# A change to a kernel

A Trainium2 kernel in raw Bass. Each change is traced through the code before it is run; then its result is given, and at the end why.

## The inputs

From the reference program:

~~~python
kernel_name = 'mk_macaron_d1_jaxref_r8_cd50b3'
~~~

The reference program's inputs, by name, type and shape:

~~~text
L0_attn_x: float32 [8, 512, 128]
L0_attn_time_mix_k: float32 [1, 1, 128]
L0_attn_time_mix_v: float32 [1, 1, 128]
L0_attn_time_mix_r: float32 [1, 1, 128]
L0_attn_time_decay: float32 [128]
L0_attn_time_first: float32 [128]
L0_attn_Wk: float32 [128, 128]
L0_attn_Wv: float32 [128, 128]
L0_attn_Wr: float32 [128, 128]
L0_attn_Wo: float32 [128, 128]
L0_ffn_gate_w: float32 [128, 8]
L0_ffn_w1: float32 [8, 128, 512]
L0_ffn_w3: float32 [8, 128, 512]
L0_ffn_w2: float32 [8, 512, 128]
~~~

## The kernel

This version passes the check below. Parts that the changes do not touch are left out, as marked.

~~~python
from contextlib import ExitStack
import concourse.bass as bass
from concourse import mybir
ALU = mybir.AluOpType
ACT = mybir.ActivationFunctionType
AX = mybir.AxisListType
F32 = mybir.dt.float32
F16 = mybir.dt.float16
BF16 = mybir.dt.bfloat16
I32 = mybir.dt.int32
U8 = mybir.dt.uint8
P = 128
B, S, D = 8, 512, 128
E, F, TOPK = 8, 512, 2
FC = F // P
JU = S // P
UNITS = (3, 2, 3)
GROUPS = len(UNITS)
U0 = tuple(sum(UNITS[:g]) for g in range(GROUPS))
UG = max(UNITS)
JG = UG * JU
T = 256
TH = T // P
NT = tuple((u * S * TOPK + E * (T - 1)) // T for u in UNITS)
RUNS = 2 * GROUPS
START = tuple(sum(NT[q % GROUPS] for q in range(r)) for r in range(RUNS + 1))
TILES = START[RUNS]
HALVES = 2 * TILES
EPS = 1e-5
WS = 64.0
MAGIC = 0x5F3759DF
NEG = -1e30
BIG = 3e38
WRING = 2
SLOTS = 2
RING = 2 * SLOTS
LOOPED = 148
NORM = [("stats", 0), ("rsqrt", 1), ("norm", 2), ("hi", 3), ("lo", 4), ("turn", 4), ("xnT", 5), ("logits", 6),
        ("keep", 7)]
MIX = [("combine", 0), ("mstats", 1), ("mrsqrt", 2), ("mnorm", 3), ("hi_m", 4), ("lo_m", 5), ("turn_m", 6),
       ("xT", 7), ("pk", 8), ("k", 9), ("pv", 9), ("v", 10), ("pr", 10), ("peak", 10), ("gaps", 11), ("r", 11),
       ("exps", 12), ("exps2", 13), ("sum_a", 14), ("sum_b", 15), ("weigh", 16), ("total", 17), ("divide", 18),
       ("divide2", 19), ("att", 20), ("out", 21), ("add", 22)]
CHOOSE = [("pick", 0), ("pick2", 1), ("count", 2), ("place", 3), ("place2", 4), ("scatter", 5), ("tiles", 5)]
APART = (8, 12, 8)
HOLDS = [("turn", "A", "xnT"), ("turn_m", "A", "xT"), ("pv", "A", "v"), ("out", "A", "add"), ("count", "A", "place2"),
         ("logits", "B", "keep"), ("pk", "B", "k"), ("pr", "B", "r"), ("count", "B", "place"),
         ("stats", "stats", "lo"), ("mstats", "stats", "lo_m"),
         ("norm", "xn", "lo"), ("mnorm", "xn", "lo_m"), ("xnT", "xnT", "keep"), ("pick", "routing", "tiles"),
         ("peak", "gaps", "exps2"), ("exps", "exps", "total"), ("sum_a", "sums", "att")]
def make_plan():
    plan, taken = [], set()
    def put(steps, start, run, b):
        at = dict(steps)
        while True:
            holds = {(what, start + i) for step, what, until in HOLDS if step in at
                     for i in range(at[step], at[until])}
            if not holds & taken:
                break
            start += 1
        taken.update(holds)
        plan.extend((start + i, step, run, b) for step, i in steps)
        return start
    def route(run, starts, last_placed):
        for b, start in enumerate(starts):
            at = put(NORM, max(start, last_placed - 5), run, b)
        return put(CHOOSE, at + dict(NORM)["keep"] + 1, run, 0) + dict(CHOOSE)["place"]
    placed = -100
    for run in range(GROUPS):
        placed = route(run, [max(placed, -100 if run == 0 else 0) + 2 * b for b in range(UNITS[run])], placed)
        placed = max(placed, 0)
    free, starts = 0, {}
    def mix(g):
        nonlocal free
        stored = 2 * START[g + 1] + 2
        for b in range(UNITS[g]):
            plan.append((stored, "gather", g, b))
            starts[g, b] = put(MIX, max(stored + 3 + 4 * b, free), g, b)
            free = starts[g, b] + APART[g]
    def route_mixed(g):
        nonlocal placed
        placed = route(GROUPS + g, [starts[g, b] + len_mix for b in range(UNITS[g])], placed)
    len_mix = dict(MIX)["add"] + 1
    for part, g in ((mix, 0), (mix, 1), (route_mixed, 0), (route_mixed, 1), (mix, 2), (route_mixed, 2)):
        part(g)
    for g in range(GROUPS - 1):
        stored = 2 * START[GROUPS + g + 1] + 2
        for b in range(UNITS[g]):
            plan.append((stored, "gather", GROUPS + g, b))
            put([("combine", 0), ("write", 3)], stored + 3 + 4 * b, GROUPS + g, b)
    plan.sort(key=lambda p: (p[0], p[1] not in [until for _, _, until in HOLDS]))
    last = [(HALVES, step, RUNS - 1, b) for step in ("gather", "combine", "write") for b in range(UNITS[-1])]
    return plan + last
PLAN = make_plan()
def count(steps, upto):
    order = [p[1:] for p in PLAN if p[1] in steps]
    return order.index(upto) + 1
def wait(eng, sem, value):
    if not isinstance(value, int) or value > 0:
        eng.wait_ge(sem, value)
def in_order(eng, half, step, halves, before_halves=None):
    for _, name, run, b in (p for p in PLAN if p[0] < 0):
        step(name, run, b)
    if before_halves:
        before_halves()
    for n in range(LOOPED):
        half(n, n % RING)
        for _, name, run, b in (p for p in PLAN if p[0] == n):
            step(name, run, b)
    at = LOOPED
    stops = sorted({-(-p[0] // RING) * RING for p in PLAN if LOOPED <= p[0] < HALVES} | {halves})
    for stop in stops:
        if stop > at:
            with eng.Fori(at // RING, stop // RING) as i:
                for k in range(RING):
                    half(i * RING + k, k)
            at = stop
        for _, name, run, b in (p for p in PLAN if LOOPED <= p[0] < HALVES and -(-p[0] // RING) * RING == stop):
            step(name, run, b)
def last_steps(step):
    for _, name, run, b in (p for p in PLAN if p[0] == HALVES):
        step(name, run, b)
def macaron_kernel(nc, x, channel_vecs, att_w, gate, w1, w3, w2, out):
    with ExitStack() as ctx:
        def sb(name, shape, dt=F32):
            return ctx.enter_context(nc.sbuf_tensor(name, shape, dt))
        def ps(name, shape, dt=F32):
            return ctx.enter_context(nc.psum_tensor(name, shape, dt))
        def sem(name):
            return ctx.enter_context(nc.semaphore(name))
        rows_in = [nc.dram_tensor(f"rows_in{g}", (NT[g] * T, 2 * D), F16, kind="Internal").ap() for g in range(GROUPS)]
        rows_out = [nc.dram_tensor(f"rows_out{g}", (NT[g] * T, D), F32, kind="Internal").ap() for g in range(GROUPS)]
        xres = sb("xres", [P, B * JU, D])
        up_w = sb("up_w", [P, E, 4, F], F16)
        down_w = sb("down_w", [P, E, FC, D])
        stage_w = sb("stage_w", [P, 2, WRING, F])
        gate_w = sb("gate_w", [P, E])
        att_raw = sb("att_raw", [P, 4, D])
        qkv_f = sb("qkv_f", [P, 6, D])
        qkv_w = sb("qkv_w", [P, 6, 2, D], F16)
        vecs = sb("vecs", [P, 5])
        omix = sb("omix", [P, 3])
        wdec = sb("wdec", [P, 2])
        wfull = sb("wfull", [P, S])
        ident = sb("ident", [P, P])
        ident16 = sb("ident16", [P, P], F16)
        upper = sb("upper", [P, P], BF16)
        ones16 = sb("ones16", [P, P], BF16)
        zrow = sb("zrow", [P, 2 * D], F16)
        e_desc = sb("e_desc", [P, JG, E])
        t_iota = sb("t_iota", [P, max(NT), E])
        stats = sb("stats", [P, JU, 6])
        mv = sb("mv", [P, JU, 2])
        var = sb("var", [P, JU])
        bits = sb("bits", [P, JU], I32)
        rstd = sb("rstd", [P, JU])
        nwt = sb("nwt", [P, JU])
        xn = sb("xn", [P, 2, JU, D])
        parts = sb("parts", [P, B * JU, 2 * D], F16)
        xnT = sb("xnT", [P, S])
        logit = sb("logit", [P, JG, E])
        rt = [sb(f"rt{i}", [P, JG, E]) for i in range(3)]
        pick = [sb(f"pick{i}", [P, JG, E]) for i in range(2)]
        mx = [sb(f"mx{i}", [P, JG]) for i in range(2)]
        kx = sb("kx", [P, JG])
        chosen = sb("chosen", [P, JG, E], BF16)
        cnt = sb("cnt", [P, E * JG])
        run_s = sb("run_s", [P, E * JG])
        one_s = sb("one_s", [P, E * JG])
        ne = sb("ne", [P, 6, E])
        nei = sb("nei", [P, E], I32)
        tcmp = sb("tcmp", [P, max(NT), E])
        teid = sb("teid", [P, TILES + 1])
        slotf = sb("slotf", [P, 2, JG])
        slot = sb("slot", [P, 2, B * JU], I32)
        wts = sb("wts", [P, 2, B * JU])
        ed = sb("ed", [P, 2, JG])
# ... lines 178 to 184 left out
        xT = sb("xT", [P, 2, 2, S + 2], F16)
# ... lines 186 to 200 left out
        att = sb("att", [P, S])
# ... lines 202 to 204 left out
        py = ps("py", [P, TH, D])
# ... lines 206 to 209 left out
        s_stage = [sem(f"stage_in{i}") for i in range(WRING)]
# ... lines 211 to 215 left out
        s_uplo = sem("up_lo_made")
# ... lines 217 to 250 left out
        A_STEPS = ("turn", "turn_m", "pv", "out", "count")
        B_STEPS = ("logits", "pk", "pr", "count")
        NORMS = ("norm", "mnorm")
        SPLITS = {"norm": "hi", "mnorm": "hi_m"}
        def units(run, b):
            u = U0[run % GROUPS] + b
            return u, slice(u * JU, (u + 1) * JU)
        def tile_of(n, k):
            return (n - k) // 2 + k // 2, k // 2
        def xn_slot(name, run, b):
            return (count(NORMS, (name, run, b)) - 1) % 2
        @block.sync
        def _(sp):
            xv = x.rearrange("b (j p) d -> p (b j) d", p=P)
            ov = out.rearrange("b (j p) d -> p (b j) d", p=P)
            for u in range(UNITS[0]):
                sp.dma_start(xres[:, u * JU:(u + 1) * JU, :], xv[:, u * JU:(u + 1) * JU, :]).then_inc(s_x[0], 16)
            sp.dma_start(gate_w[:], gate).then_inc(s_small, 16)
            sp.dma_start(vecs[:], channel_vecs).then_inc(s_small, 16)
            sp.dma_start(att_raw[:], att_w).then_inc(s_small, 16)
            def fill(g):
                sp.dma_start(rows_in[g].rearrange("(p r) c -> p r c", p=P),
                             zrow[:, None, :].to_broadcast([P, NT[g] * TH, 2 * D])).then_inc(s_fill[g], 16)
            sp.wait_ge(s_zrow, 1)
            fill(0)
            with sp.Fori(0, E // WRING) as i:
                for k in range(WRING):
                    sp.wait_ge(s_uplo, i * WRING + k + 1)
                    for n, a in enumerate((w1, w3)):
                        sp.dma_start(stage_w[:, n, k, :], a[bass.ds(i * WRING + k, 1), :, :].rearrange(
                            "e d f -> d (e f)")).then_inc(s_stage[k], 16)
            sp.dma_start(down_w[:], w2.rearrange("e (c p) d -> p e c d", p=P)).then_inc(s_w2, 16)
            for g in range(1, GROUPS):
                js = slice(U0[g] * JU, (U0[g] + UNITS[g]) * JU)
                sp.dma_start(xres[:, js, :], xv[:, js, :]).then_inc(s_x[g], 16)
                fill(g)
            def rows(tensors, t):
                run = max(r for r in range(RUNS) if START[r] <= t)
                i = t - START[run]
                return tensors[run % GROUPS][i * T:(i + 1) * T, :].rearrange("(h p) c -> p h c", p=P)
            def load(t):
                if t in START:
                    run = START.index(t)
                    sp.wait_ge(s_scat[run % GROUPS], 16 * TOPK * JU * UNITS[run % GROUPS] * (run // GROUPS + 1))
                wait(sp, s_turn, t - SLOTS + 1)
                sp.dma_start(rin[:, t % SLOTS, :, :], rows(rows_in, t)).then_inc(s_rin[t % SLOTS], 16)
            def store(t):
                sp.wait_ge(s_yrow, t + 1)
                sp.dma_start(rows(rows_out, t), yrow[:, t % SLOTS, :, :]).then_inc(s_yst[t % SLOTS], 16)
            def step(name, run, b):
                if name == "write":
                    u, js = units(run, b)
                    sp.wait_ge(s_comb, count(("combine",), ("combine", run, b)))
                    sp.dma_start(ov[:, js, :], xres[:, js, :]).then_inc(s_out, 16)
            for t in range(SLOTS):
                load(t)
            for t in range(TILES + 1):
                if t + SLOTS < TILES:
# ... lines 309 to 311 left out
                for _, name, run, b in (p for p in PLAN if p[0] in (2 * t, 2 * t + 1)):
                    step(name, run, b)
            sp.wait_ge(s_out, 16 * B)
        @block.gpsimd
        def _(pool):
# ... lines 317 to 324 left out
            pool.tensor_copy(ident16[:], ident[:]).then_inc(s_const, 1)
            pool.iota(e_desc[:], [[0, JG], [-1, E]], E, 0, allow_small_or_imprecise_dtypes=True).then_inc(s_const, 1)
            pool.iota(t_iota[:], [[1, max(NT)], [0, E]], 0, 0, allow_small_or_imprecise_dtypes=True).then_inc(s_const, 1)
            for _, name, run, b in PLAN:
                g = run % GROUPS
                if name == "scatter":
                    pool.wait_ge(s_slots, run + 1)
                    pool.wait_ge(s_lo, max(count(("lo", "lo_m"), ("lo", run, i)) for i in range(UNITS[g])))
                    if run < GROUPS:
                        pool.wait_ge(s_fill[g], 16)
                    for j in range(U0[g] * JU, (U0[g] + UNITS[g]) * JU):
                        for c in range(TOPK):
                            pool.indirect_dma_start(
                                rows_in[g][:], bass.IndirectOffsetOnAxis(ap=slot[:, c, j:j + 1], axis=0),
                                parts[:, j, :], None).then_inc(s_scat[g], 16)
                if name == "gather":
                    if b == 0:
                        for k in range(SLOTS):
                            pool.wait_ge(s_yst[k], 16 * len(range(k, START[run + 1], SLOTS)))
                    before = [p[1:] for p in PLAN if p[1] == "gather" and p[3] == b]
                    if before.index((name, run, b)):
                        _, last_run, _ = before[before.index((name, run, b)) - 1]
                        pool.wait_ge(s_comb, count(("combine",), ("combine", last_run, b)))
                    for j in range(JU):
                        for c in range(TOPK):
# ... lines 350 to 354 left out
        def _(act):
            act.wait_ge(s_small, 16 * 3)
            act.activation(wdec[:, 0:1], vecs[:, 3:4], ACT.Exp).then_inc(s_wexp, 1)
            def split_weights():
                with act.Fori(0, E // WRING) as i:
                    for k in range(WRING):
                        act.wait_ge(s_stage[k], 32 * i + 32)
                        act.activation(up_w[:, bass.ds(i * WRING + k, 1), 0::2, :].rearrange("p e a f -> p (e a) f"),
                                       stage_w[:, :, k, :], ACT.Copy, scale=WS).then_inc(s_uphi, 1)
                act.wait_ge(s_qf, 1)
                act.activation(qkv_w[:, :, 0, :], qkv_f[:], ACT.Copy, scale=WS).then_inc(s_qhi, 1)
            def copy_T(t, slot, halves_done=0):
                act.wait_ge(s_turn, t + 1)
                wait(act, s_up, halves_done)
                act.activation(rT[:, slot, :, :], pT[:], ACT.Copy).then_inc(s_rT, 1)
            def copy_y(t, slot, rounds):
                act.wait_ge(s_y, 2 * t + 2)
                wait(act, s_yst[slot], 16 * rounds)
                act.activation(yrow[:, slot, :, :], py[:], ACT.Copy).then_inc(s_yrow, 1)
            def half(n, k):
                t, slot = tile_of(n, k)
                if k % 2 == 0 and not (isinstance(n, int) and n == HALVES - 2):
                    copy_T(t + 1, (slot + 1) % SLOTS, n)
                act.wait_ge(s_up, n + 1)
                act.activation(sil[:, k % 2, :], pa[k % 2][:], ACT.Silu, scale=1.0 / WS).then_inc(s_sil, 1)
                if k % 2 and not (isinstance(n, int) and n == 1):
                    copy_y(t - 1, (slot - 1) % SLOTS, (n - k - (RING if k == 1 else 0)) // RING)
            def step(name, run, b):
                u, js = units(run, b)
                me = (name, run, b)
                if name in ("hi", "hi_m"):
                    src = ("norm" if name == "hi" else "mnorm", run, b)
                    act.wait_ge(s_xn, count(NORMS, src))
                    act.activation(parts[:, js, 0:D], xn[:, xn_slot(*src), :, :], ACT.Copy).then_inc(s_hi, 1)
                if name == "xnT":
                    act.wait_ge(s_afull, count(A_STEPS, ("turn", run, b)))
                    wait(act, s_bfull, count(("xnT",), me) and last_logits(run, b))
                    act.activation(xnT[:], bkA[:], ACT.Copy).then_inc(s_aread, 1)
                if name == "keep":
                    act.wait_ge(s_bfull, count(B_STEPS, ("logits", run, b)))
# ... lines 395 to 405 left out
                if name == "k":
                    act.wait_ge(s_bfull, count(B_STEPS, ("pk", run, b)))
                    wait(act, s_att, count(("att",), ("att", run, b)) - 2)
                    act.activation(kk[:, u % 2, :], bkB[:], ACT.Copy, scale=1.0 / WS).then_inc(s_bread, 1)
                if name == "v":
# ... lines 411 to 415 left out
                if name == "exps":
                    act.wait_ge(s_min, count(("gaps",), ("gaps", run, b)))
                    wait(act, s_sums, count(("total",), ("total", run, b)) - 1)
                    act.activation(e1[:], mn[:], ACT.Exp)
                if name == "exps2":
                    act.activation(e2[:], mxx[:], ACT.Exp, scale=-1.0).then_inc(s_exp, 1)
            def last_logits(run, b):
                i = count(("logits",), ("logits", run, b))
                order = [p[1:] for p in PLAN if p[1] == "logits"]
                return count(B_STEPS, order[i - 2]) if i >= 2 else 0
            in_order(act, half, step, before_halves=lambda: (split_weights(), copy_T(0, 0)), halves=HALVES - RING)
            for n in range(HALVES - RING, HALVES):
                half(n, n % RING)
            copy_y(TILES - 1, (TILES - 1) % SLOTS, (TILES - 1) // SLOTS)
        @block.vector
        def _(dve):
            chained = [0]
            def link(ins):
                chained[0] += 1
                ins.then_inc(s_chain, 1)
                dve.wait_ge(s_chain, chained[0])
            dve.memset(zrow[:], 0.0).then_inc(s_zrow, 1)
            dve.sem_inc(s_uplo, WRING)
            dve.memset(ones16[:], 1.0)
            dve.memset(one_s[:], 1.0)
            dve.memset(pp[:, 0:1], NEG)
            dve.memset(aa[:, 0:1], 0.0)
            dve.memset(bb[:, 0:1], 0.0)
            dve.memset(wfull[:], 0.0)
            dve.memset(teid[:], 0.0)
            link(dve.memset(xT[:, :, :, 0:2], 0.0))
            def statistics(run, b):
                _, js = units(run, b)
                for j in range(JU):
                    ins = dve.bn_stats(stats[:, j, :], xres[:, js, :][:, j, :])
                link(ins)
                for j in range(JU):
                    ins = dve.bn_aggr(mv[:, j, :], stats[:, j, :])
                link(ins)
            def rsqrt():
                link(dve.tensor_scalar(var[:], mv[:, :, 1], EPS, None, ALU.add))
                link(dve.tensor_scalar(bits[:], var[:].bitcast(I32), 1, None, ALU.logical_shift_right))
                link(dve.tensor_scalar(rstd[:].bitcast(I32), bits[:], -1.0, float(MAGIC), ALU.mult, ALU.add))
                for _ in range(3):
                    link(dve.tensor_tensor(nwt[:], rstd[:], rstd[:], ALU.mult))
                    link(dve.scalar_tensor_tensor(nwt[:], nwt[:], -0.5, var[:], ALU.mult, ALU.mult))
                    link(dve.scalar_tensor_tensor(rstd[:], nwt[:], 1.5, rstd[:], ALU.add, ALU.mult))
            def normalise(name, run, b):
                _, js = units(run, b)
                i, at = count(NORMS, (name, run, b)), xn_slot(name, run, b)
                if i > 2:
                    order = [p[1:] for p in PLAN if p[1] in NORMS]
                    old, orun, ob = order[i - 3]
                    dve.wait_ge(s_hi, count(("hi", "hi_m"), (SPLITS[old], orun, ob)))
                    if old == "norm":
                        dve.wait_ge(s_afull, count(A_STEPS, ("turn", orun, ob)))
                for j in range(JU):
                    ins = dve.tensor_scalar(xn[:, at, j, :], xres[:, js, :][:, j, :], mv[:, j, 0:1], rstd[:, j:j + 1],
                                            ALU.subtract, ALU.mult)
                ins.then_inc(s_xn, 1)
            def parts_lo(name, run, b):
                u, js = units(run, b)
                src = ("norm" if name == "lo" else "mnorm", run, b)
                dve.wait_ge(s_xn, count(NORMS, src))
                dve.wait_ge(s_hi, count(("hi", "hi_m"), (SPLITS[src[0]], run, b)))
                dve.tensor_tensor(parts[:, js, D:2 * D], xn[:, xn_slot(*src), :, :], parts[:, js, 0:D],
                                  ALU.subtract).then_inc(s_lo, 1)
            def pick_expert(run, c):
                g = run % GROUPS
                jg = JU * UNITS[g]
                lg, masked, first, picked = logit[:, 0:jg, :], rt[0][:, 0:jg, :], rt[1][:, 0:jg, :], pick[c][:, 0:jg, :]
                def per_token(v):
                    return v[:, 0:jg, None].to_broadcast([P, jg, E])
                if c == 0:
                    dve.wait_ge(s_const, 7)
                    dve.wait_ge(s_bread, max(count(B_STEPS, ("logits", run, b)) for b in range(UNITS[g])))
                src = masked if c else lg
                link(dve.tensor_reduce(mx[c][:, 0:jg], src, AX.X, ALU.max))
# ... lines 494 to 499 left out
                else:
                    wait(dve, s_ed, run)
                    dve.tensor_tensor(ed[:, 1, 0:jg], mx[1][:, 0:jg], mx[0][:, 0:jg], ALU.subtract)
                    dve.tensor_tensor(chosen[:, 0:jg, :], pick[0][:, 0:jg, :], pick[1][:, 0:jg, :],
                                      ALU.add).then_inc(s_chosen, 1)
            def place(run):
                g = run % GROUPS
                jg = JU * UNITS[g]
# ... lines 508 to 522 left out
                link(dve.tensor_tensor(run_e, run_e, ne[:, 5, :, None].to_broadcast([P, E, jg]), ALU.add))
            def place2(run):
                g = run % GROUPS
                jg = JU * UNITS[g]
# ... lines 527 to 534 left out
                for c in range(TOPK):
                    link(dve.tensor_reduce(slotf[:, c, 0:jg], rt[1 + c][:, 0:jg, :], AX.X, ALU.add))
                dve.tensor_copy(slot[:, :, js], slotf[:, :, 0:jg]).then_inc(s_slots, 1)
            def tiles_and_weights(run):
                g, n0 = run % GROUPS, START[run]
# ... lines 540 to 550 left out
                link(dve.tensor_scalar(wts[:, 0, js], mx[1][:, 0:jg], 1.0 / WS, None, ALU.mult))
                dve.tensor_tensor(wts[:, 1, js], wts[:, 0, js], ed[:, 0, 0:jg], ALU.mult).then_inc(s_routed, 1)
            def weights():
                dve.wait_ge(s_small, 16 * 3)
# ... lines 555 to 559 left out
                for i in range(3):
                    dve.tensor_scalar(qkv_f[:, i, :], att_raw[:, i, :], vecs[:, i:i + 1], None, ALU.mult)
                    ins = dve.tensor_scalar(qkv_f[:, 3 + i, :], att_raw[:, i, :], omix[:, i:i + 1], None, ALU.mult)
                ins.then_inc(s_qf, 1)
                with dve.Fori(0, E // WRING) as i:
                    for k in range(WRING):
                        e = i * WRING + k
                        dve.wait_ge(s_uphi, e + 1)
                        dve.scalar_tensor_tensor(
                            up_w[:, bass.ds(e, 1), 1::2, :].rearrange("p e a f -> p (e a) f"), stage_w[:, :, k, :], WS,
                            up_w[:, bass.ds(e, 1), 0::2, :].rearrange("p e a f -> p (e a) f"),
                            ALU.mult, ALU.subtract).then_inc(s_uplo, 1)
                dve.wait_ge(s_qf, 1)
                dve.wait_ge(s_qhi, 1)
                dve.scalar_tensor_tensor(qkv_w[:, :, 1, :], qkv_f[:], WS, qkv_w[:, :, 0, :],
                                         ALU.mult, ALU.subtract).then_inc(s_qlo, 1)
            def half(n, k):
                dve.wait_ge(s_sil, n + 1)
                wait(dve, s_y, n - RING + 1)
                dve.tensor_tensor(h[:, k, :, :].rearrange("p c t -> p (c t)"), sil[:, k % 2, :], pb[k % 2][:],
                                  ALU.mult).then_inc(s_h, 1)
            def combine(run, b):
                g, (u, js) = run % GROUPS, units(run, b)
                runs = [p[2] for p in PLAN if p[1] == "gather" and p[3] == b]
                dve.wait_ge(s_gat[b], 16 * TOPK * JU * (runs.index(run) + 1))
                for c in range(TOPK):
                    for j in range(JU):
                        xj = xres[:, js, :][:, j, :]
                        ins = dve.scalar_tensor_tensor(xj, yg[:, b, c, j, :], wts[:, c, u * JU + j:u * JU + j + 1],
                                                       xj, ALU.mult, ALU.add)
                    if c == 0:
                        link(ins)
                ins.then_inc(s_comb, 1)
                dve.wait_ge(s_comb, count(("combine",), ("combine", run, b)))
            def step(name, run, b):
                u, _ = units(run, b)
                k, v, r = kk[:, u % 2, :], vv[:, u % 2, :], tr[:, u % 2, :]
                if name == "combine":
                    combine(run, b)
                if name in ("stats", "mstats"):
                    if name == "stats" and run < GROUPS:
                        dve.wait_ge(s_x[run], 16 * (UNITS[0] if run == 0 else 1))
                    statistics(run, b)
                if name in ("rsqrt", "mrsqrt"):
                    rsqrt()
                if name in NORMS:
                    normalise(name, run, b)
                if name in ("lo", "lo_m"):
                    parts_lo(name, run, b)
                if name == "pick":
                    pick_expert(run, 0)
                if name == "pick2":
                    pick_expert(run, 1)
                if name == "place":
                    place(run)
                if name == "place2":
                    place2(run)
                if name == "tiles":
                    tiles_and_weights(run)
                if name == "peak":
                    dve.wait_ge(s_bread, count(B_STEPS, ("pk", run, b)))
                    link(dve.tensor_tensor_scan(pp[:, 1:], wfull[:], k, NEG, ALU.add, ALU.max))
                    link(dve.scalar_tensor_tensor(dd[:], pp[:, 0:S], vecs[:, 4:5], k, ALU.subtract, ALU.subtract))
                if name == "gaps":
                    wait(dve, s_exp, count(("exps2",), ("exps2", run, b)) - 1)
                    dve.tensor_scalar(mn[:, 0, :], dd[:], 0.0, None, ALU.min)
                    dve.tensor_scalar(mxx[:, 0, :], dd[:], 0.0, None, ALU.max)
                    dve.tensor_scalar(mn[:, 1, :], dd[:], wdec[:, 1:2], 0.0, ALU.add, ALU.min)
                    dve.tensor_scalar(mxx[:, 1, :], dd[:], wdec[:, 1:2], 0.0, ALU.add, ALU.max).then_inc(s_min, 1)
                if name == "sum_a":
                    dve.wait_ge(s_exp, count(("exps2",), ("exps2", run, b)))
                    dve.wait_ge(s_aread, count(A_STEPS, ("pv", run, b)))
                    link(dve.tensor_tensor(kv[:], e2[:, 1, :], v, ALU.mult))
# ... lines 633 to 639 left out
                if name == "total":
                    dve.tensor_tensor(num[:], num[:], tm[:], ALU.add)
                    dve.tensor_tensor(den[:], den[:], e2[:, 0, :], ALU.add).then_inc(s_sums, 1)
                    dve.wait_ge(s_sums, count(("total",), ("total", run, b)))
                if name == "divide":
                    dve.wait_ge(s_bread, count(B_STEPS, ("pr", run, b)))
# ... lines 646 to 649 left out
                if name == "att":
                    link(dve.reciprocal(tm[:, 3 * S // 4:], den[:, 3 * S // 4:]))
                    dve.tensor_tensor(att[:], num[:], tm[:], ALU.mult).then_inc(s_att, 1)
                if name == "add":
                    u, js = units(run, b)
                    at = count(A_STEPS, ("out", run, b))
                    dve.wait_ge(s_afull, at)
                    dve.tensor_tensor(xres[:, js, :], xres[:, js, :], bkA[:].rearrange("p (j d) -> p j d", d=D),
                                      ALU.add).then_inc(s_aread, 1)
                    dve.wait_ge(s_aread, at)
            in_order(dve, half, step, before_halves=weights, halves=HALVES)
            last_steps(step)
        @block.tensor
        def _(pe):
# ... lines 664 to 666 left out
            def turn_tile(t, slot):
                loads = t // SLOTS + 1 if isinstance(t, int) else (t - slot) // SLOTS + 1
                pe.wait_ge(s_rin[slot], 16 * loads)
                wait(pe, s_rT, t)
                for part in range(2):
                    for hh in range(TH):
                        mm = pe.transpose(pT[:, part, hh * P:(hh + 1) * P],
                                          rin[:, slot, hh, part * D:(part + 1) * D], ident16[:])
                mm.then_inc(s_turn, 1)
            def up_chunk(k, c, e):
                for bank, w in ((pa[k % 2], 0), (pb[k % 2], 2)):
                    for i, (wp, xp) in enumerate(((0, 0), (0, 1), (1, 0))):
                        at = 2 * ((w + wp) * F + (k % 2 * (FC // 2) + c) * P)
                        mm = pe.matmul(bank[:, c * T:(c + 1) * T],
                                       up_bytes[:, bass.ds(e * (2 * 4 * F) + at, 2 * P)].bitcast(F16),
                                       rT[:, k // 2, xp, :], start=(i == 0), stop=(i == 2))
                return mm
            def down(n, k, e):
                pe.wait_ge(s_h, n + 1)
                if k % 2 == 0:
                    wait(pe, s_yrow, tile_of(n, k)[0])
                for c in range(FC // 2):
                    at = 4 * (k % 2 * (FC // 2) + c) * D
                    w = down_bytes[:, bass.ds(e * (4 * FC * D) + at, 4 * D)].bitcast(F32)
                    for hh in range(TH):
                        mm = pe.matmul(py[:, hh, :], h[:, k, c, hh * P:(hh + 1) * P], w,
                                       start=(k % 2 == 0 and c == 0 and hh == 0),
                                       stop=(k % 2 == 1 and c == FC // 2 - 1), skip_group_check=True)
                mm.then_inc(s_y, 1)
            experts = [None] * SLOTS
            def load_expert(t, slot):
                both = pe.value_load(eid[0:1, bass.ds(t, 1)], min_val=0, max_val=E * E - 1)
                experts[slot] = pe.snap(both % E, min_val=0, max_val=E - 1)
                return both
            def half(n, k):
                t, slot = tile_of(n, k)
                looped = not isinstance(n, int)
                if not looped and k % 2 == 0 and t in START:
                    pe.wait_ge(s_routed, START.index(t) + 1)
                if k % 2 == 0 and not (looped and k == 2):
                    both = load_expert(t, slot)
# ... lines 708 to 722 left out
            def bank_free(s_read, uses):
                wait(pe, s_read, uses - 1)
            def project(u, i, bank):
                n = 0
                for f, start in ((i, 2), (3 + i, 1)):
                    for wp, xp in ((0, 0), (0, 1), (1, 0)):
                        mm = pe.matmul(bank[:], qkv_w[:, f, wp, :], xT[:, u % 2, xp, start:start + S],
                                       start=(n == 0), stop=(n == 5))
                        n += 1
                return mm
            def step(name, run, b):
                u, js = units(run, b)
                me = (name, run, b)
# ... lines 736 to 739 left out
                if name == "turn":
                    pe.wait_ge(s_xn, count(NORMS, ("norm", run, b)))
                    for j in range(JU):
                        mm = pe.transpose(bkA[:, j * P:(j + 1) * P], xn[:, xn_slot("norm", run, b), j, :], ident[:])
# ... lines 744 to 751 left out
                if name == "count":
                    pe.wait_ge(s_chosen, run + 1)
                    cols = UNITS[run % GROUPS] * JU * E
                    cv = chosen[:].rearrange("p j e -> p (j e)")[:, 0:cols]
                    pe.matmul(bkB[:, 0:cols], ones16[:], cv, start=True, stop=True).then_inc(s_bfull, 1)
                    pe.matmul(bkA[:, 0:cols], upper[:], cv, start=True, stop=True).then_inc(s_afull, 1)
                if name == "turn_m":
                    pe.wait_ge(s_lo, count(("lo", "lo_m"), ("lo_m", run, b)))
                    a16 = bkA[:].bitcast(F16)
                    for part in range(2):
                        for j in range(JU):
                            mm = pe.transpose(a16[:, part * S + j * P:part * S + (j + 1) * P],
                                              parts[:, u * JU + j, part * D:(part + 1) * D], ident16[:])
                    mm.then_inc(s_afull, 1)
                if name == "pk":
                    pe.wait_ge(s_qlo, 1)
                    pe.wait_ge(s_aread, count(A_STEPS, ("turn_m", run, b)))
                    project(u, 0, bkB).then_inc(s_bfull, 1)
                if name == "pv":
                    project(u, 1, bkA).then_inc(s_afull, 1)
                if name == "pr":
                    project(u, 2, bkB).then_inc(s_bfull, 1)
                if name == "out":
                    pe.wait_ge(s_att, count(("att",), ("att", run, b)))
                    for j in range(JU):
                        mm = pe.matmul(bkA[:, j * P:(j + 1) * P], att[:, j * P:(j + 1) * P], att_raw[:, 3, :],
                                       start=True, stop=True)
                    mm.then_inc(s_afull, 1)
            def weights_in():
                turn_tile(0, 0)
                pe.wait_ge(s_uplo, E + WRING)
                pe.wait_ge(s_w2, 16)
            in_order(pe, half, step, before_halves=weights_in, halves=HALVES - RING)
            for n in range(HALVES - RING, HALVES):
                half(n, n % RING)
            for n in range(HALVES - 2, HALVES):
                down(n, n % RING, experts[(TILES - 1) % SLOTS])
def kernel(L0_attn_x, L0_attn_time_mix_k, L0_attn_time_mix_v, L0_attn_time_mix_r, L0_attn_time_decay,
           L0_attn_time_first, L0_attn_Wk, L0_attn_Wv, L0_attn_Wr, L0_attn_Wo, L0_ffn_gate_w, L0_ffn_w1,
           L0_ffn_w3, L0_ffn_w2):
    import numpy as np
    import concourse.bacc as bacc
    from concourse.bass_utils import run_bass_kernel_spmd
    vec = [L0_attn_time_mix_k, L0_attn_time_mix_v, L0_attn_time_mix_r, L0_attn_time_decay, L0_attn_time_first]
    arrays = {
        "x": np.ascontiguousarray(L0_attn_x),
# ... lines 798 to 806 left out
    args = [nc.dram_tensor(f"in_{n}", a.shape, mybir.dt.from_np(a.dtype), kind="ExternalInput").ap()
            for n, a in arrays.items()]
    out = nc.dram_tensor("out_0", (B, S, D), F32, kind="ExternalOutput").ap()
# ... lines 810 to 813 left out
~~~

## The check

Each version is built for the chip and then run in the instruction-level simulator with its race detector on. The run must end, and the outputs must be finite and agree with the reference within bounds. A version can fail by a data race, a semaphore race, a deadlock, NaN or inf, wrong values, a read of memory that it has not written, or a refusal by the build. The simulator fills memory that was never written with NaN and refuses most reads of bytes that still belong to an earlier tile.

## Change 1, to the kernel above

~~~diff
--- before.py
+++ after.py
@@ -1,3 +1,4 @@
+from collections import Counter
 from contextlib import ExitStack
 import concourse.bass as bass
 from concourse import mybir
@@ -14,7 +15,7 @@
 E, F, TOPK = 8, 512, 2
 FC = F // P
 JU = S // P
-UNITS = (3, 2, 3)
+UNITS = (3, 3, 2)
 GROUPS = len(UNITS)
 U0 = tuple(sum(UNITS[:g]) for g in range(GROUPS))
 UG = max(UNITS)
@@ -31,7 +32,7 @@
 MAGIC = 0x5F3759DF
 NEG = -1e30
 BIG = 3e38
-WRING = 2
+WRING = 4
 SLOTS = 2
 RING = 2 * SLOTS
 LOOPED = 148
@@ -42,53 +43,72 @@
        ("exps", 12), ("exps2", 13), ("sum_a", 14), ("sum_b", 15), ("weigh", 16), ("total", 17), ("divide", 18),
        ("divide2", 19), ("att", 20), ("out", 21), ("add", 22)]
 CHOOSE = [("pick", 0), ("pick2", 1), ("count", 2), ("place", 3), ("place2", 4), ("scatter", 5), ("tiles", 5)]
-APART = (8, 12, 8)
+ATT = [step for step, _ in MIX].index("att") + 1
 HOLDS = [("turn", "A", "xnT"), ("turn_m", "A", "xT"), ("pv", "A", "v"), ("out", "A", "add"), ("count", "A", "place2"),
          ("logits", "B", "keep"), ("pk", "B", "k"), ("pr", "B", "r"), ("count", "B", "place"),
          ("stats", "stats", "lo"), ("mstats", "stats", "lo_m"),
          ("norm", "xn", "lo"), ("mnorm", "xn", "lo_m"), ("xnT", "xnT", "keep"), ("pick", "routing", "tiles"),
          ("peak", "gaps", "exps2"), ("exps", "exps", "total"), ("sum_a", "sums", "att")]
+COST = {"dve": {"combine": 1.5, "stats": 1.2, "mstats": 1.2, "rsqrt": 1.5, "mrsqrt": 1.5, "norm": 1.3, "mnorm": 1.3,
+                "lo": 0.6, "lo_m": 0.6, "peak": 1.2, "gaps": 1.4, "sum_a": 1.2, "sum_b": 1.2, "weigh": 1.2,
+                "total": 1.2, "divide": 1.5, "divide2": 1.7, "att": 1.5, "add": 0.6, "pick": 1.3, "pick2": 1.3,
+                "place": 2.2, "place2": 1.2, "tiles": 1.7},
+        "act": {"hi": 0.5, "hi_m": 0.5, "xnT": 0.5, "keep": 0.2, "xT": 1.0, "k": 0.5, "v": 0.5, "r": 0.5,
+                "exps": 1.7, "exps2": 1.7, "count": 2.6}}
+ROOM = {"dve": 1.9, "act": 1.7}
 def make_plan():
-    plan, taken = [], set()
-    def put(steps, start, run, b):
-        at = dict(steps)
-        while True:
-            holds = {(what, start + i) for step, what, until in HOLDS if step in at
-                     for i in range(at[step], at[until])}
-            if not holds & taken:
-                break
-            start += 1
-        taken.update(holds)
-        plan.extend((start + i, step, run, b) for step, i in steps)
-        return start
-    def route(run, starts, last_placed):
-        for b, start in enumerate(starts):
-            at = put(NORM, max(start, last_placed - 5), run, b)
-        return put(CHOOSE, at + dict(NORM)["keep"] + 1, run, 0) + dict(CHOOSE)["place"]
-    placed = -100
-    for run in range(GROUPS):
-        placed = route(run, [max(placed, -100 if run == 0 else 0) + 2 * b for b in range(UNITS[run])], placed)
-        placed = max(placed, 0)
-    free, starts = 0, {}
-    def mix(g):
-        nonlocal free
+    chains = []
+    def chain(steps, run, b, first, follows=()):
+        chains.append((steps, run, b, first, list(follows), []))
+        return chains[-1]
+    def route(run, normed):
+        chain(CHOOSE, run, 0, 0, normed)
+    for run in range(1, GROUPS):
+        route(run, [chain(NORM, run, b, 0) for b in range(UNITS[run])])
+    for g in range(GROUPS):
         stored = 2 * START[g + 1] + 2
-        for b in range(UNITS[g]):
-            plan.append((stored, "gather", g, b))
-            starts[g, b] = put(MIX, max(stored + 3 + 4 * b, free), g, b)
-            free = starts[g, b] + APART[g]
-    def route_mixed(g):
-        nonlocal placed
-        placed = route(GROUPS + g, [starts[g, b] + len_mix for b in range(UNITS[g])], placed)
-    len_mix = dict(MIX)["add"] + 1
-    for part, g in ((mix, 0), (mix, 1), (route_mixed, 0), (route_mixed, 1), (mix, 2), (route_mixed, 2)):
-        part(g)
+        mixed = [chain(MIX, g, b, stored + 3 + 4 * b) for b in range(UNITS[g])]
+        route(GROUPS + g, [chain(NORM, GROUPS + g, b, 0, [mixed[b]]) for b in range(UNITS[g])])
     for g in range(GROUPS - 1):
         stored = 2 * START[GROUPS + g + 1] + 2
         for b in range(UNITS[g]):
-            plan.append((stored, "gather", GROUPS + g, b))
-            put([("combine", 0), ("write", 3)], stored + 3 + 4 * b, GROUPS + g, b)
-    plan.sort(key=lambda p: (p[0], p[1] not in [until for _, _, until in HOLDS]))
+            chain([("combine", 0), ("write", 3)], GROUPS + g, b, stored + 3 + 4 * b)
+    first = range(UNITS[0])
+    plan = [(-1, "stats", 0, b) for b in first] + [(-1, "rsqrt", 0, 0)]
+    for b in first:
+        plan += [(-1, step, 0, b) for step, _ in NORM[2:]]
+    plan += [(-1, step, 0, 0) for step, _ in CHOOSE]
+    held = {}
+    for half in range(HALVES):
+        load = Counter()
+        for g in range(RUNS - 1):
+            if half == 2 * START[g + 1] + 2:
+                plan += [(half, "gather", g, b) for b in range(UNITS[g % GROUPS])]
+        for k, (steps, run, b, start, follows, done) in enumerate(chains):
+            lane = [c for c in chains[:k] if c[0] is steps]
+            while len(done) < len(steps):
+                step, at = steps[len(done)]
+                due = done[-1] + at - steps[len(done) - 1][1] if done else start
+                takes = [what for name, what, _ in HOLDS if name == step]
+                frees = [what for _, what, name in HOLDS if name == step]
+                if (half < due or any(len(c[5]) <= len(done) for c in lane[-1:])
+                        or any(len(c[5]) < len(c[0]) or c[5][-1] >= half for c in follows)
+                        or any(held.get(what) is not None for what in takes if what not in frees)
+                        or step == "xT" and any(c[5] and len(c[5]) < ATT for c in lane[:-1])
+                        or step == "keep" and any(len(c[5]) < 2 or c[5][1] >= half for c in chains
+                                                  if c[0] is CHOOSE and c[1] < run)
+                        or any(load[eng] and load[eng] + COST[eng].get(step, 0) > ROOM[eng] for eng in COST
+                               if step in COST[eng])):
+                    break
+                for what in frees:
+                    held[what] = None
+                for what in takes:
+                    held[what] = k
+                for eng in COST:
+                    load[eng] += COST[eng].get(step, 0)
+                done.append(half)
+                plan.append((half, step, run, b))
+    assert all(len(c[5]) == len(c[0]) for c in chains)
     last = [(HALVES, step, RUNS - 1, b) for step in ("gather", "combine", "write") for b in range(UNITS[-1])]
     return plan + last
 PLAN = make_plan()
@@ -150,11 +170,11 @@
         e_desc = sb("e_desc", [P, JG, E])
         t_iota = sb("t_iota", [P, max(NT), E])
         stats = sb("stats", [P, JU, 6])
-        mv = sb("mv", [P, JU, 2])
-        var = sb("var", [P, JU])
-        bits = sb("bits", [P, JU], I32)
-        rstd = sb("rstd", [P, JU])
-        nwt = sb("nwt", [P, JU])
+        mv = sb("mv", [P, UG, JU, 2])
+        var = sb("var", [P, UG, JU])
+        bits = sb("bits", [P, UG, JU], I32)
+        rstd = sb("rstd", [P, UG, JU])
+        nwt = sb("nwt", [P, UG, JU])
         xn = sb("xn", [P, 2, JU, D])
         parts = sb("parts", [P, B * JU, 2 * D], F16)
         xnT = sb("xnT", [P, S])
@@ -273,17 +293,20 @@
                              zrow[:, None, :].to_broadcast([P, NT[g] * TH, 2 * D])).then_inc(s_fill[g], 16)
             sp.wait_ge(s_zrow, 1)
             fill(0)
-            with sp.Fori(0, E // WRING) as i:
-                for k in range(WRING):
-                    sp.wait_ge(s_uplo, i * WRING + k + 1)
-                    for n, a in enumerate((w1, w3)):
-                        sp.dma_start(stage_w[:, n, k, :], a[bass.ds(i * WRING + k, 1), :, :].rearrange(
-                            "e d f -> d (e f)")).then_inc(s_stage[k], 16)
+            def stage(k, e):
+                for n, a in enumerate((w1, w3)):
+                    sp.dma_start(stage_w[:, n, k, :], a[bass.ds(e, 1), :, :].rearrange("e d f -> d (e f)")
+                                 ).then_inc(s_stage[k], 16)
+            for k in range(WRING):
+                stage(k, k)
             sp.dma_start(down_w[:], w2.rearrange("e (c p) d -> p e c d", p=P)).then_inc(s_w2, 16)
             for g in range(1, GROUPS):
                 js = slice(U0[g] * JU, (U0[g] + UNITS[g]) * JU)
                 sp.dma_start(xres[:, js, :], xv[:, js, :]).then_inc(s_x[g], 16)
                 fill(g)
+            for e in range(WRING, E):
+                sp.wait_ge(s_uplo, e - WRING + 1)
+                stage(e % WRING, e)
             def rows(tensors, t):
                 run = max(r for r in range(RUNS) if START[r] <= t)
                 i = t - START[run]
@@ -435,7 +458,6 @@
                 ins.then_inc(s_chain, 1)
                 dve.wait_ge(s_chain, chained[0])
             dve.memset(zrow[:], 0.0).then_inc(s_zrow, 1)
-            dve.sem_inc(s_uplo, WRING)
             dve.memset(ones16[:], 1.0)
             dve.memset(one_s[:], 1.0)
             dve.memset(pp[:, 0:1], NEG)
@@ -450,16 +472,17 @@
                     ins = dve.bn_stats(stats[:, j, :], xres[:, js, :][:, j, :])
                 link(ins)
                 for j in range(JU):
-                    ins = dve.bn_aggr(mv[:, j, :], stats[:, j, :])
+                    ins = dve.bn_aggr(mv[:, b, j, :], stats[:, j, :])
                 link(ins)
-            def rsqrt():
-                link(dve.tensor_scalar(var[:], mv[:, :, 1], EPS, None, ALU.add))
-                link(dve.tensor_scalar(bits[:], var[:].bitcast(I32), 1, None, ALU.logical_shift_right))
-                link(dve.tensor_scalar(rstd[:].bitcast(I32), bits[:], -1.0, float(MAGIC), ALU.mult, ALU.add))
+            def rsqrt(bs):
+                v, r, w = var[:, bs, :], rstd[:, bs, :], nwt[:, bs, :]
+                link(dve.tensor_scalar(v, mv[:, bs, :, 1], EPS, None, ALU.add))
+                link(dve.tensor_scalar(bits[:, bs, :], v.bitcast(I32), 1, None, ALU.logical_shift_right))
+                link(dve.tensor_scalar(r.bitcast(I32), bits[:, bs, :], -1.0, float(MAGIC), ALU.mult, ALU.add))
                 for _ in range(3):
-                    link(dve.tensor_tensor(nwt[:], rstd[:], rstd[:], ALU.mult))
-                    link(dve.scalar_tensor_tensor(nwt[:], nwt[:], -0.5, var[:], ALU.mult, ALU.mult))
-                    link(dve.scalar_tensor_tensor(rstd[:], nwt[:], 1.5, rstd[:], ALU.add, ALU.mult))
+                    link(dve.tensor_tensor(w, r, r, ALU.mult))
+                    link(dve.scalar_tensor_tensor(w, w, -0.5, v, ALU.mult, ALU.mult))
+                    link(dve.scalar_tensor_tensor(r, w, 1.5, r, ALU.add, ALU.mult))
             def normalise(name, run, b):
                 _, js = units(run, b)
                 i, at = count(NORMS, (name, run, b)), xn_slot(name, run, b)
@@ -470,7 +493,7 @@
                     if old == "norm":
                         dve.wait_ge(s_afull, count(A_STEPS, ("turn", orun, ob)))
                 for j in range(JU):
-                    ins = dve.tensor_scalar(xn[:, at, j, :], xres[:, js, :][:, j, :], mv[:, j, 0:1], rstd[:, j:j + 1],
+                    ins = dve.tensor_scalar(xn[:, at, j, :], xres[:, js, :][:, j, :], mv[:, b, j, 0:1], rstd[:, b, j:j + 1],
                                             ALU.subtract, ALU.mult)
                 ins.then_inc(s_xn, 1)
             def parts_lo(name, run, b):
@@ -601,7 +624,7 @@
                         dve.wait_ge(s_x[run], 16 * (UNITS[0] if run == 0 else 1))
                     statistics(run, b)
                 if name in ("rsqrt", "mrsqrt"):
-                    rsqrt()
+                    rsqrt(slice(b, b + 1) if name == "mrsqrt" or run else slice(0, UNITS[0]))
                 if name in NORMS:
                     normalise(name, run, b)
                 if name in ("lo", "lo_m"):
@@ -779,7 +802,7 @@
                     mm.then_inc(s_afull, 1)
             def weights_in():
                 turn_tile(0, 0)
-                pe.wait_ge(s_uplo, E + WRING)
+                pe.wait_ge(s_uplo, E)
                 pe.wait_ge(s_w2, 16)
             in_order(pe, half, step, before_halves=weights_in, halves=HALVES - RING)
             for n in range(HALVES - RING, HALVES):
~~~

### Trace

**Step 1. Hunks in order.**
- `Counter` import: used by the planner.
- `UNITS` becomes (3, 3, 2): `NT`, `START`, and the slices into `xres`, `parts`, `slot`, `wts`.
- `WRING` 2 to 4: `stage_w`, `s_stage`, staging loops.
- `APART` removed, `ATT`, `COST`, `ROOM` added, `make_plan` rewritten: the half in which every step is issued on every engine.
- `mv`, `var`, `bits`, `rstd`, `nwt` gain a `UG` axis.
- SP staging: four experts up front, the rest after `down_w` and the x loads, waiting on `s_uplo`.
- DVE: `sem_inc(s_uplo, WRING)` removed.
- `statistics`, `rsqrt(bs)`, `normalise` index by b; one rsqrt serves all units of run 0.
- PE: final wait becomes `s_uplo >= E`.

**Step 2. Numbers.** Three units give (3072 + 2040) // 256 = 19 tiles, two give 4088 // 256 = 15. `NT` = (19, 19, 15), and `START` = 0, 19, 38, 53, 72, 91, 106. `TILES` = 106, `HALVES` = 212, `LOOPED` = 148.

**Step 3. Staging.** Can slot k be overwritten before both readers finish? Expert 4 waits `s_uplo >= 1`, expert 7 waits `>= 4`. The increment for expert e comes from the DVE op reading `stage_w`, and that op first waits `s_uphi >= e + 1`, so the ACT read of the slot is finished too. ACT waits `32 * i + 32` with i = 0, 1, which is two DMAs of 16 per use. The second pair is issued only after the first was consumed, so no count mixes. The total of `s_uplo` is 8 = `E`, as PE now expects. SP waits on `s_uplo` after issuing x and `down_w`, which need nothing from it. The added SBUF is 2*2*512*4 = 8 KiB per partition; the total cannot be formed, because allocations are left out.

**Step 4. Norm buffers.** At -1 the order is stats 0, 1, 2, one rsqrt on `slice(0, 3)`, then the norms. Each `statistics` links its aggregate before `stats` is reused. `mv[:, bs, :, 1]` has shape [P, 3, 4], matching `var[:, bs, :]`. Later runs write and read slot b only, and "stats" is held until "lo". Every slot is written before it is read.

**Step 5. Parity and prologue.** The mix chains take u = 0..7 in order, so `u % 2` alternates. The "xT" rule demands that every chain but the immediate predecessor has passed `att`, so that reuse is covered. In the prologue NORM and CHOOSE appear in dependency order.

**Step 6. Does the planner respect deadlines?** The old plan used fixed offsets. The new one delays a step while `load[eng] + COST > ROOM`, and its only final test is that all chains finish. Nothing checks that a run is routed before its tiles are consumed. When is each needed? ACT `half(n, k)` with even k calls `copy_T(t + 1, ...)`. For n = 142, k = 2, `tile_of` gives t = 70 + 1 = 71, so ACT waits `s_turn >= 73` for tile 72, the first tile of run 4. Its slots must come from a DVE step in half 141 or earlier.

**Step 7. Earliest half for place2 of run 4.** DVE `ROOM` is 1.9. Any two steps costing 1.2 or more total at least 2.4, so a half takes only one such step. Heavy steps of one mix: combine, mstats, mrsqrt, mnorm, peak, gaps, sum_a, sum_b, weigh, total, divide, divide2, att = 13. NORM has stats, rsqrt, norm = 3. CHOOSE up to place2 has pick, pick2, place, place2 = 4.

Run 4's CHOOSE follows three NORMs, each following its own mix of group 1. Lane order (`len(c[5]) <= len(done)`) puts the mixes of group 0 and routing of run 3 before those. No mix step is placed before 2*19 + 2 + 3 = 43. Required heavy steps: 6*13 + 6*3 + 4 + 4 = 104. With no idle half at all they occupy 43..146. So place2 of run 4 is at half 146 or later, against a limit of 141.

**Step 8. Is the count excessive for group 0 alone?** Three mixes, three NORMs and place2 total 39 + 9 + 4 = 52, so at best half 94. A hand run with bank and ACT limits gives C0 att 63, C1 att 75, C2 att 87, C2 add 89, last keep 97, pick 98. Count is held to 101 because the fourth mix has bank A at 99, and place2 falls at 103. Tile 53 is needed by ACT in half 104. Run 3 is at the edge but seems to fit. The miss for run 4 does not depend on this hand run.

**Step 9. Follow run 4.** DVE in half 142 executes `dve.wait_ge(s_sil, 143)`. That increment is ACT's `Silu` of half 142, behind `copy_T(72)` and `s_turn >= 73`. PE's `turn_tile(72, 0)` waits `s_rin[0] >= 16 * 37`. SP `load(72)` has t in `START`, run = 4, and waits `s_scat[1] >= 16*2*4*3*2 = 768`. The pool's scatter for run 4 waits `s_slots >= 5`. That fifth increment is in `place2`, which `in_order` emits on DVE after half 146 or later, behind half 142. The circle is DVE, pool, SP, PE, ACT, DVE.

Can an earlier scatter supply the 768? Run 1 adds only 16*2*12 = 384. Could the omitted part of PE's `half` bypass it? The `copy_T` wait is printed, and `s_turn` counts turns, each behind its `s_rin` wait. The Trainium skill's page on debugging hangs names an unsatisfiable set of semaphore waits as a usual cause of a kernel hang.

**Step 10. Remaining places.** Would `assert all(...)` stop the build first? Heavy steps from half 43 are 8*13 + 8*3 + 3*5 + 6 = 149, reaching about 191 before idle halves, below 212, so it probably passes, though the full schedule is not worked out here. The wait in `normalise` on an old `turn` could also point forward if bank A blocked that turn for long; the group 0 hand run shows no such case.

**Step 11. Weighing.** Staging and per-unit statistics hold. The new load limit pushes run 4's slots past the half whose tile needs them. That circle is certain for any completed plan. A failed planner assertion is a smaller possibility. The forecast is a deadlock around half 142.

Verdict before the run: it deadlocks (chance of passing: 6 in 100).

### Result

The version deadlocked.

~~~text
DeadlockException: Deadlock detected!
simulate(): machine quiescent with 5 timeline(s) still parked — deadlock:
  Core 0: SP waits for PL, PL waits for SP.
  The program has branches, so an instruction said to be still to come may never run.
  Core 0: SP is stuck at I-370 (EventSemaphore, just before kernel.py:319): scattered1 (Sem133) is 384 and must be >= 768. PL I-1104 (DMACopy, kernel.py:360) would add 16, but comes 51 instructions after I-1025, where PL is stuck; 23 more instructions would add to it.
  Core 0: PL is stuck at I-1025 (EventSemaphore, just before kernel.py:373): y_stored0 (Sem144) is 560 and must be >= 576. SP I-377 (DMACopy, kernel.py:322) would add 16, but comes 4 instructions after I-370, where SP is stuck; 17 more instructions would add to it.
  Core 0: PE is stuck at I-13033 (EventSemaphore, just before kernel.py:696): tile_in0 (Sem135) is 576 and must be >= 592. SP I-371 (DMACopy, kernel.py:319) would add 16, but comes 1 instruction after I-370, where SP is stuck; 16 more instructions would add to it.
  Core 0: ACT is stuck at I-2304 (EventSemaphore, just before kernel.py:392): tile_turned (Sem137) is 72 and must be >= 73. PE I-13037 (Matmult, kernel.py:696) would add 1, but comes 4 instructions after I-13033, where PE is stuck; 31 more instructions would add to it.
  Core 0: DVE is stuck at I-4690 (EventSemaphore, just before kernel.py:602): silu_done (Sem140) is 142 and must be >= 143. ACT I-2307 (Activation, kernel.py:402) would add 1, but comes 2 instructions after I-2304, where ACT is stuck; 65 more instructions would add to it.
~~~

## Trying a fix

Steps 7 and 9 found it: ROOM puts run 4's place2 at 146 or later, so scattered1 stays 384, needing 768, before tile 72. Run 3's gather also blocks PL at y_stored0 560. Scatter must come earlier; wider ROOM supplies that, without idle bank A holds or norms preceding pending turns.

~~~diff
--- before.py
+++ after.py
@@ -56,5 +56,5 @@
         "act": {"hi": 0.5, "hi_m": 0.5, "xnT": 0.5, "keep": 0.2, "xT": 1.0, "k": 0.5, "v": 0.5, "r": 0.5,
                 "exps": 1.7, "exps2": 1.7, "count": 2.6}}
-ROOM = {"dve": 1.9, "act": 1.7}
+ROOM = {"dve": 4.6, "act": 3.4}
 def make_plan():
     chains = []
@@ -95,5 +95,6 @@
                         or any(len(c[5]) < len(c[0]) or c[5][-1] >= half for c in follows)
                         or any(held.get(what) is not None for what in takes if what not in frees)
-                        or step == "xT" and any(c[5] and len(c[5]) < ATT for c in lane[:-1])
+                        or step == "turn_m" and any(c[5] and len(c[5]) < ATT for c in lane[:-1])
+                        or step in ("norm", "mnorm") and any(c[0] is NORM and len(c[5]) == 5 for c in chains)
                         or step == "keep" and any(len(c[5]) < 2 or c[5][1] >= half for c in chains
                                                   if c[0] is CHOOSE and c[1] < run)
~~~

Three heavy DVE steps now usually fit in a half. A hand run puts place2 near 93 for run 3, 134 for run 4 and 166 for run 5, before the limits 103, 141 and 180. Testing the reuse at turn_m frees bank A sooner, and norms cannot overtake a pending turn. The denser order may expose a wait or race in left-out lines, and run 4 has only a few halves of slack. Chance of passing: 77 in 100.

The patched version passed the check.

The passing run shows that a wider `ROOM`, together with the two changed rules, gives a schedule that meets every tile's need; it was not run on a chip. The patch cures the fault and keeps a load cap, though a much looser one. It gives up the earlier `turn_m`. The `turn_m` and norm rules were not tested alone, so neither is proven necessary. The forecast's halves 93, 134 and 166 remain a hand run. `make_plan` still compares no scatter with its tile.

## Why change 1 failed

The rule is the code's own waits: an engine that executes in order needs a planned step placed before the half on its queue whose wait, through the other engines, depends on that step's result. The change's `load[eng] + COST[eng].get(step, 0) > ROOM[eng]` delayed steps without looking at that half. The original planner had no load cap, so several DVE steps could share a half. A chip would hang too: the Trainium skill's page on debugging hangs lists unsatisfiable semaphore waits as a cause.

The trace in hindsight. The forecast was right, by the right cause, and step 7 decided it. Its "104" omits run 3's `tiles`, which frees "routing" before run 4's `pick`: 105 steps reach half 147, a tighter bound, but "146 or later" stays valid. The numbers in step 9 hold. It missed the link that stopped the pool: not `s_slots >= 5` but run 3's earlier gather, which closes a shorter circle with SP. Its own circle through DVE is also implied by the code. Step 8 leans on an unprinted hand run ("place2 falls at 103"); the result settles only that run 3 came in time. Step 10's doubt about the assertion is settled, since the failing version built and ran. Its doubt about `normalise` is not: the patched version adds a rule against it, but no run showed that fault.

To carry over. When a static planner gains a load cap, count the steps the cap serialises before each producer and compare the half reached with the first half that consumes its result. Also check what an in-order queue places ahead of that producer.
